# A change to a kernel

A Trainium2 kernel in raw Bass. Each change is traced through the code before it is run; then its result is given, and at the end why.

## The inputs

From the reference program:

~~~python
kernel_name = 'mk_early_fusion_d2_tok_img256_r4_ecc6dc'
~~~

The reference program's inputs, by name, type and shape:

~~~text
x: float32 [8, 1, 1024, 64]
txt: float32 [8, 32, 64]
L0_tok_d_gamma_batched: float32 [1024, 1024]
L0_tok_Wq: float32 [64, 64]
L0_tok_bq: float32 [64]
L0_tok_Wk: float32 [64, 64]
L0_tok_bk: float32 [64]
L0_tok_Wv: float32 [64, 64]
L0_tok_bv: float32 [64]
L0_tok_Wo: float32 [64, 64]
L0_tok_bo: float32 [64]
L0_tok_prelu_a: float32 []
L0_attn_qkv_w: float32 [64, 192]
L0_attn_qkv_b: float32 [192]
L0_attn_proj_w: float32 [64, 64]
L0_attn_proj_b: float32 [64]
L0_attn_rpb_table: float32 [127, 8]
L0_ffn_gate_w: float32 [64, 16]
L0_ffn_gate_b: float32 [16]
L0_ffn_w1: float32 [16, 64, 128]
L0_ffn_b1: float32 [16, 128]
L0_ffn_w2: float32 [16, 128, 64]
L0_ffn_b2: float32 [16, 64]
L0_ffn_gamma: float32 [64]
L0_ffn_beta: float32 [64]
L1_attn_Wq: float32 [64, 64]
L1_attn_Wkv: float32 [128, 64]
L1_attn_Wproj: float32 [64, 64]
L1_attn_bproj: float32 [64]
L1_ffn_ln1_w: float32 [64]
L1_ffn_ln2_w: float32 [64]
L1_ffn_wq: float32 [64, 64]
L1_ffn_wk: float32 [32, 64]
L1_ffn_wv: float32 [32, 64]
L1_ffn_wo: float32 [64, 64]
L1_ffn_router_w: float32 [8, 64]
L1_ffn_w1: float32 [8, 170, 64]
L1_ffn_w2: float32 [8, 64, 170]
L1_ffn_w3: float32 [8, 170, 64]
~~~

## The kernel

This version passes the check below. Parts that the changes do not touch are left out, as marked.

~~~python
from contextlib import ExitStack
import numpy as np
import concourse.bass as bass
from concourse import mybir
F32 = mybir.dt.float32
BF16 = mybir.dt.bfloat16
U32 = mybir.dt.uint32
ALU = mybir.AluOpType
ACT = mybir.ActivationFunctionType
AX = mybir.AxisListType
P = 128
B = 8
TX = 1024
TT = 32
N = TX + TT
C = 64
NT = 9
FULL = 8
NPAD = NT * P
BANK = 512
# ... lines 21 to 24 left out
class Names:
    def __init__(self, nc, ctx, const, stage):
        self.nc, self.ctx, self.const, self.stage = nc, ctx, const, stage
        self.side = ("left", "right")[const["building"] % 2]
    def sb(self, name, shape, dt=F32):
        return self.ctx.enter_context(self.nc.sbuf_tensor(f"{self.stage}_{name}", shape, dt, side=self.side))
    def sems(self, *names):
        held, made = self.const["held"][self.const["building"]]
        new = [held.enter_context(self.nc.semaphore(f"{self.stage}_{n}")) for n in names]
        made.extend(new)
        return new
    def pool_dma(self, const, n):
        return [const["ctx"].enter_context(self.nc.semaphore(f"{self.stage}_pool_dma{i}")) for i in range(n)]
# ... lines 38 to 92 left out
    parts = const["early"].get((no + 1, who), {})
    if slot in parts:
# ... lines 95 to 106 left out
def apart(eng, const):
    eng.sem_inc(const["passed"], 1)
def build_constants(pool, const):
    zeroed, made = const["zeroed"], const["made"]
    pool.memset(const["eye"][:, :], 0.0).then_inc(zeroed, 1)
    pool.memset(const["eye16"][:, :], 0.0).then_inc(zeroed, 1)
    pool.wait_ge(zeroed, 2)
# ... lines 114 to 116 left out
def at_least(eng, sem, value):
    if not isinstance(value, int) or value > 0:
        eng.wait_ge(sem, value)
def by_two(eng, step):
    step(0, 0, True, False)
    for it in range(0, (B - 2) // 2):
        for u in range(2):
            step(it * 2 + (1 + u), (1 + u) % 2, False, False)
    step(B - 1, (B - 1) % 2, False, True)
# ... lines 126 to 131 left out
def arrived(eng, sems, b, par, n=1):
    eng.wait_ge(sems[par], (b // 2 + 1) * 16 * n if isinstance(b, int) else (b - par) * 8 * n + 16 * n)
def token_mix(nc, a, const, ps, h_out):
    nt = FULL
# ... lines 136 to 138 left out
    place = {"activate": 1, "y_turn": 2, "x_turn": 3, "qk": 5, "v": 9, "rest": 7, "stack": 10}
    ACC, SIDE = (2, 3), (5, 6, 7)
    QK_BANK, V_BANK = (7, 5, 6, 7), 5
    with ExitStack() as ctx:
        nm = Names(nc, ctx, const, "mix")
        gam = nm.sb("gam", [P, nt, TX])
        gamT = nm.sb("gamT", [P, nt, TX])
# ... lines 146 to 154 left out
        x = nm.sb("x", [P, 2, nt, C])
        xrest = nm.sb("xrest", [P, nt, C])
        xs = nm.sb("xs", [P, nt, 4, C], BF16)
        x1 = nm.sb("x1", [P, TX], BF16)
        x2 = nm.sb("x2", [P, TX], BF16)
        hi2 = nm.sb("hi2", [P, 2, BANK], BF16)
        rest2 = nm.sb("rest2", [P, 4, BANK])
        mid2 = nm.sb("mid2", [P, 2, BANK], BF16)
        q1 = nm.sb("q1", [P, 2, TX], BF16)
        q2 = nm.sb("q2", [P, 2, TX], BF16)
        kA = nm.sb("kA", [P, 2, TX], BF16)
# ... lines 166 to 176 stand in the diff
                 "yt_mm", "res_made", "stored", "txt_out")
        S = dict(zip(names, nm.sems(*names)))
        x_in = nm.sems("x_in0", "x_in1")
        gam_in = nm.sems("gam_in0", "gam_in1")
        GT = (*range(0, NS, 2), *range(1, NS, 2))
        block = const["block"]
        h_img = h_out.rearrange("(b n) c -> b n c", n=N)
        def beside(b, par, first, last, n, end_parts, front_parts):
            for at, part in end_parts:
                if at == n and not first:
                    part(b - 1, 1 - par)
# ... lines 188 to 204 left out
        def _(sp):
            enter(sp, const, "sp")
            def load(b, par):
                sp.dma_start(x[:, par, :, :], a["x"][bass.ds(b, 1), 0].rearrange("b (t p) c -> p (b t) c", p=P))\
                    .then_inc(x_in[par], 16)
            load(0, 0)
            for i in range(nt):
                sp.dma_start(gam[:, i, :], a["L0_tok_d_gamma_batched"][i * P:(i + 1) * P, :]).then_inc(gam_in[i // 4], 16)
# ... lines 213 to 217 left out
            sp.wait_ge(S["rest_made"], 1)
            load(2, 0)
            sp.dma_start(h_img[:, TX:N, :], a["txt"]).then_inc(S["txt_out"], 16)
            for it in range(0, (B - 4) // 2):
                for u in range(2):
                    b = it * 2 + u
                    store(b)
                    sp.wait_ge(S["rest_made"], b + 2)
                    load(b + 3, (u + 1) % 2)
            sp.wait_ge(S["rest_made"], B - 2)
# ... lines 228 to 233 left out
        def _(pool):
            enter(pool, const, "pool")
            def front(b, par):
                pool.wait_ge(S["hi_made"], b + 1)
                pool.tensor_tensor(xrest[:, :, :], x[:, par, :, :], xs[:, :, 0, :], ALU.subtract).then_inc(S["rest_made"], 1)
                pool.wait_ge(S["mid_made"], b + 1)
                pool.tensor_tensor(xs[:, :, 2, :], xrest[:, :, :], xs[:, :, 1, :], ALU.subtract).then_inc(S["low_made"], 1)
# ... lines 241 to 306 left out
            def step(b, par, first, last):
                for n in range(NS):
                    scores(b, par, n + 2, last)
                    if n % 2:
                        weigh(b, par, n // 2)
                    beside(b, par, first, last, n, end_parts, front_parts)
# ... lines 313 to 344 left out
        def _(act):
# ... lines 346 to 359 left out
            def front(b, par):
# ... lines 361 to 366 left out
                def mid(i):
                    act.wait_ge(S["qrest_made"], b * 4 + i + 1)
                    dst = mid2[:, i, :] if i < 2 else kB[:, par, (i % 2) * BANK:(i % 2 + 1) * BANK]
                    act.activation(dst, rest2[:, i, :], ACT.Identity).then_inc(S["qmid_made"], 1)
                for i in range(4):
                    act.wait_ge(S["qk_mm"], b * 4 + i + 1)
                    dst = hi2[:, i, :] if i < 2 else kA[:, par, (i % 2) * BANK:(i % 2 + 1) * BANK]
# ... lines 374 to 388 left out
            def step(b, par, first, last):
                if not first:
                    end(b - 1, 1 - par)
                    end_rows(b - 1, 1 - par)
                if not last:
                    front(b + 1, 1 - par)
                if b + 2 < B:
                    split(b + 2, par)
# ... lines 397 to 423 left out
        def _(dve):
            enter(dve, const, "dve")
            def rest(i):
                def part(b, par):
                    dve.wait_ge(S["qhi_made"], b * 4 + i + 1)
                    src = hi2[:, i, :] if i < 2 else kA[:, par, (i % 2) * BANK:(i % 2 + 1) * BANK]
# ... lines 430 to 447 left out
            def values(b, par):
                dve.wait_ge(S["v_mm"], b + 1)
                dve.tensor_tensor(v[:, par, :, :], ps[:, V_BANK, :].rearrange("p (t c) -> p t c", c=C),
                                  bv[:, :].unsqueeze(1).broadcast_to([P, nt, C]), ALU.add).then_inc(S["v_made"], 1)
            def activate(b, par):
                dve.wait_ge(S["y_cp"], b + 1)
                dve.tensor_scalar(neg[:, :], y[:, :], 0.0, slope[:, 0:1], ALU.min, ALU.mult).then_inc(S["neg_made"], 1)
                dve.wait_ge(S["neg_made"], b + 1)
                at_least(dve, S["yt_mm"], b)
                dve.scalar_tensor_tensor(yact[:, :], y[:, :], 0.0, neg[:, :], ALU.max, ALU.add).then_inc(S["y_act"], 1)
# ... lines 458 to 460 left out
            def step(b, par, first, last):
                for n in range(NS):
                    dve.wait_ge(S["s_mm"], b * NS + n + 1)
                    at_least(dve, S["pv_mm"], b * nt + n // 2 - 1)
                    dve.tensor_tensor(g[:, n % 4, :], ps[:, n % 2, :], gamT[:, n // 2, (n % 2) * BANK:(n % 2 + 1) * BANK],
                                      ALU.mult).then_inc(S["g_made"], 1)
                    beside(b, par, first, last, n, end_parts, front_parts)
# ... lines 468 to 470 left out
            dve.tensor_tensor(wr[:, :], wf[:, :], wA[:, :], ALU.subtract).then_inc(S["wr_made"], 1)
            dve.wait_ge(S["wb_made"], 1)
            dve.tensor_tensor(wC[C:P, :], wr[C:P, :], wB[C:P, :], ALU.subtract).then_inc(S["wc_made"], 1)
# ... lines 474 to 480 left out
            for i in range(4):
                rest(i)(0, 0)
# ... lines 483 to 492 left out
            by_two(dve, step)
# ... lines 494 to 497 left out
def ln_scale(dve, stats, var, rstd, sq, sems, k, n):
    var_made, root_made, rstd_made = sems
    dve.tensor_scalar(var[:, 0:n], stats[:, 0:n, 1], LN_EPS, None, ALU.add).then_inc(var_made, 1)
    dve.wait_ge(root_made, k + 1)
    dve.reciprocal(rstd[:, 0:n], sq[:, 0:n]).then_inc(rstd_made, 1)
def heads_prep(nc, a, const, ps, h_in, qt_d, kt_d, v_d, vt_d):
    H, D = 8, 8
    R = 64
    with ExitStack() as ctx:
        nm = Names(nc, ctx, const, "pre")
        h = nm.sb("h", [P, 2, NT, C])
        bst = nm.sb("bst", [P, NT, 6])
        stats = nm.sb("stats", [P, NT, 2])
# ... lines 511 to 524 stand in the diff
        t126r = nm.sb("t126r", [P, 2, H])
        (w_in, w_scaled, zeroed, ones_set, t_in, t_split, consts_set, st_made, agg_made, var_made, tail_set, half_set,
         rstd_made, xn_made, xt_mm, xt_cp, qkv_mm, hi_made, rest_made, qmid_made, kmid_made, low_made, qt_mm, qt_cp, kt_cp,
         tail_cp, vt_made, q_out, k_out, vt_out) = nm.sems(
            "w_in", "w_scaled", "zeroed", "ones_set", "t_in", "t_split", "consts_set", "st_made", "agg_made",
            "var_made", "tail_set", "half_set", "rstd_made", "xn_made", "xt_mm", "xt_cp", "qkv_mm", "hi_made", "rest_made",
# ... lines 531 to 536 stand in the diff
        def tiles(m):
            return 2 if m < NB - 1 else 1
        def parts(x, m, slot0, n, step=1):
            t = x[:, 2 * m:2 * m + tiles(m), :].rearrange("p t (h r) -> p (t h) r", r=R)
            t = t[:, :, (1 + slot0) * D:7 * D].rearrange("p a (s d) -> p a s d", d=D)
            return t[:, :, 0:(n - 1) * step + 1:step, :]
        arrived_rows = const["ready_of"][const["building"] - 1]
        def ready(sp, b):
            for x in (q_out, k_out, vt_out):
                sp.wait_ge(x, 16 * (b + 1))
            sp.wait_ge(v_out[b % 2], 16 * (b // 2 + 1))
        const["ready_of"][const["building"]] = ready
        def load(sp, b, par):
            arrived_rows(sp, b)
            src = h_b[bass.ds(b, 1), :, :]
            sp.dma_start(h[:, par, 0:FULL, :], src[:, 0:TX, :].rearrange("b (t p) c -> p (b t) c", p=P)).then_inc(h_in_s[par], 16)
            for r in (0, TT):
                sp.dma_start(h[r:r + TT, par, FULL, :], src[:, TX:N, :].rearrange("b n c -> (b n) c")).then_inc(h_in_s[par], 16)
        def measure(dve, b, par):
            arrived(dve, h_in_s, b, par, 3)
            for t in range(NT):
                st = dve.bn_stats(bst[:, t, :], h[:, par, t, :])
            st.then_inc(st_made, 1)
            dve.wait_ge(st_made, b + 1)
            apart(dve, const)
            for t in range(NT):
                st = dve.bn_aggr(stats[:, t, :], bst[:, t, :])
            st.then_inc(agg_made, 1)
            dve.wait_ge(agg_made, b + 1)
            dve.tensor_scalar(var[:, :], stats[:, :, 1], LN_EPS, None, ALU.add).then_inc(var_made, 1)
# ... lines 567 to 575 stand in the diff
            sp.dma_start(w[0:C, :], a["L0_attn_qkv_w"]).then_inc(w_in, 16)
            sp.dma_start(w[C:C + 1, :], a["L0_attn_qkv_b"].rearrange("(o c) -> o c", o=1)).then_inc(w_in, 16)
            sp.dma_start(t126[:, :], a["L0_attn_rpb_table"][126:127, :].broadcast_to([P, H])).then_inc(t_in, 16)
            load(sp, 1, 1)
        const["early"][const["building"], "dve"] = {1: lambda dve: measure(dve, 0, 0), 2: lambda dve: norm(dve, 0, 0)}
        yield fetch
        @block.sync
# ... lines 583 to 668 stand in the diff
                    if c >= 3:
                        if c % 2:
                            pe.wait_ge(qt_cp, b * 4 + (c - 3) // 2 + 1)
# ... lines 672 to 719 stand in the diff
                                        ps[s * TT:(s + 1) * TT, 3 + NB - 1, 2 * C:3 * C]
                                        .rearrange("p (h d) -> p h d", d=D)[:, s:H:2, :], ACT.Identity)
# ... lines 722 to 803 stand in the diff
    stage = "cau"
    U = 4
    PPB = kt_d.shape[1]
    pairs = B * PPB
    RM = 96
    MR = 8
    D = 16
    DV = D + 1
    RING, MRING, QT = 4, 3, 3
    groups = []
    for t in range(3):
# ... lines 815 to 821 left out
    group_of = [n for n, (_, g) in enumerate(groups) for _ in g]
    third_last = [max(n for n, (t, _) in enumerate(groups) if t == x) for x in range(3)]
    maxes = []
    for j in range(FULL):
        n = -(-(j + 1) * P // BANK)
# ... lines 827 to 830 left out
    side = ([("max", 1, m) for m in range(AHEAD, NM)] + [("max", 2, m) for m in range(BETWEEN)]
            + [("turn", 1, w) for w in range(QT)] + [("max", 2, m) for m in range(BETWEEN, AHEAD)])
    assert len(side) % MRING == 0
    cut = [len(side) * c // NU for c in range(NU + 1)]
    with ExitStack() as ctx:
        nm = Names(nc, ctx, const, stage)
        qT = nm.sb("qT", [P, U, 2, N], BF16)
        kT = nm.sb("kT", [P, U, N], BF16)
# ... lines 839 to 848 left out
        (set_up, mpart_set, ms_set, mask_set, s_mm, p_made, pv_mm, o_cp, mx_mm, mx_red, m_row, m_hi, m_r1, m_mid, c_made,
         t_mm, t_cp) = nm.sems(
# ... lines 851 to 853 left out
        loads = nm.sems("load0", "load1", "load2", "load3")
# ... lines 855 to 870 left out
        def load(sp, it, u):
            bi, pp = pair_of(it, u)
            if pp == 0:
                arrived_heads(sp, (it * U + u) // PPB)
            for dst, src in ((qT[:, u, :, :], qt_d[bi, pp].rearrange("b w p n -> p (b w) n")),
                             (kT[:, u, :], kt_d[bi, pp].rearrange("b p n -> (b p) n")),
                             (v[:, u, :, :, :], v_d[bi, pp].rearrange("b p (t s d) -> (b p) t s d", t=NT, s=2)),
                             (vt[:, u, :, :], vt_d[bi].rearrange("b p (h d) -> (b p) h d", d=32)[:, 2 * pp:2 * pp + 2, :])):
                sp.dma_start(dst, src).then_inc(loads[u], 16)
# ... lines 880 to 895 left out
        def _(pool):
# ... lines 897 to 905 left out
            def step(it):
                for u in range(U):
                    pool.wait_ge(o_cp, (it * U + u + 1) * 3)
                    for g in range(4):
                        s, par = g // 2, g % 2
                        bi, pp = pair_of(it, u)
                        r = (2 * pp + s) * DV
                        dst = o_d[bi, par, r:r + DV, :].rearrange("b p n -> (b p) n")
                        pool.dma_start(dst, o[32 * g:32 * g + DV, u % 2, :]).then_inc(stored[u % 2], 16)
# ... lines 915 to 917 left out
        def _(pe):
# ... lines 919 to 948 left out
            def turn(w, slot):
                bank = ps[:, 4 + slot, :].bitcast(BF16)
                if w == QT - 1:
                    mm = pe.transpose(bank[:, 0:2 * TT], ms[0:2 * TT, FULL, 0:P], eye[0:2 * TT, 0:2 * TT])
                else:
                    for t in range(FULL):
                        mm = pe.transpose(bank[:, t * P:(t + 1) * P], ms[:, t, w * P:(w + 1) * P], eye[:, :])
                mm.then_inc(t_mm, 1)
            def side_step(it, u, pos, last):
# ... lines 958 to 960 left out
                k, slot = it * U + u, (u + ahead) % U
# ... lines 962 to 1106 left out
            def step(it, last):
                for u in range(U - 1 if last else U):
                    make(it * U + u + 1, (u + 1) % U)
# ... lines 1110 to 1112 left out
def attend_heads(nc, a, const, ps, qt_d, kt_d, v_d, vt_d, o_d, corner):
# ... lines 1114 to 1117 left out
    D = 8
    DV = D + 1
# ... lines 1120 to 1134 left out
    cut = [len(side) * c // NU for c in range(NU + 1)]
    with ExitStack() as ctx:
        nm = Names(nc, ctx, const, stage)
        qT = nm.sb("qT", [P, U, N], BF16)
        mz = nm.sb("mz", [P, 2, NT, P], BF16)
        kT = nm.sb("kT", [P, U, N], BF16)
# ... lines 1141 to 1225 left out
        def _(pool):
# ... lines 1227 to 1231 left out
            def step(it):
                for u in range(U):
                    pool.wait_ge(o_cp, (it * U + u + 1) * 3)
                    for g in range(4):
                        s, par = g // 2, g % 2
                        r = (2 * u + s) * DV
                        dst = o_d[bass.ds(it, 1), par, r:r + DV, :].rearrange("b p n -> (b p) n")
                        pool.dma_start(dst, o[32 * g:32 * g + DV, u % 2, :]).then_inc(stored[u % 2], 16)
# ... lines 1240 to 1242 left out
        def _(pe):
# ... lines 1244 to 1276 left out
            def turn(w, u, pos):
# ... lines 1278 to 1285 left out
            def side_step(it, u, pos, last):
# ... lines 1287 to 1289 left out
                k, slot = it * U + u, (u + ahead) % U
# ... lines 1291 to 1442 left out
            def step(it, last):
                for u in range(U - 1 if last else U):
                    make(it * U + u + 1)
# ... lines 1446 to 1449 left out
def project(nc, a, const, ps, stage, heads, D, o_d, w_in_d, bias_d, res_d, h_out, least=None):
    NO = o_d.shape[1]
    DV = D + 1
    HR = heads * DV
    OB, RB = 3, 4
    with ExitStack() as ctx:
        nm = Names(nc, ctx, const, stage)
# ... lines 1457 to 1464 left out
        res = nm.sb("res", [P, RB, NT, C])
# ... lines 1466 to 1479 left out
        parts = ((0, C), (C, HR))
        arrived_heads = const["ready_of"][const["building"] - 1]
        def load(eng, b):
            arrived_heads(eng, b)
            at_least(eng, S["sum_made" if NO == 2 else "ot_mm"], b - OB + 1)
            for r0, r1 in parts:
                eng.dma_start(o[r0:r1, b % OB, :, :], o_d[bass.ds(b, 1), :, r0:r1, :].rearrange("b e r n -> r (b e) n"))\
                    .then_inc(o_in[b % OB], 16)
# ... lines 1488 to 1557 left out
        def _(pe):
            enter(pe, const, "pe")
            def front(b, par):
# ... lines 1561 to 1565 left out
                for t in range(NT):
                    src = osum[:, par, t * P:t * P + rows(t)] if NO == 2 else o[:, b % OB, 0, t * P:t * P + rows(t)]
# ... lines 1568 to 1570 left out
            def turn(b, par):
# ... lines 1572 to 1665 left out
def moe(nc, a, const, ps, stage, relu, E, h_in, outer, h_out, gate_w, gate_b, norm_w, w1_d, b1_d, w3_d, w2_d, b2_d,
# ... lines 1667 to 1683 left out
    with ExitStack() as ctx:
        nm = Names(nc, ctx, const, stage)
# ... lines 1686 to 1699 left out
        stats = nm.sb("stats", [P, MT, 2])
        var = nm.sb("var", [P, MT])
        half = nm.sb("half", [P, MT])
        rstd = nm.sb("rstd", [P, MT])
        cen = nm.sb("cen", [P, MT, C])
        xn = nm.sb("xn", [P, 2, MT, C])
# ... lines 1706 to 1734 left out
        res = nm.sb("res", [P, MT, C])
# ... lines 1736 to 1744 left out
        WB, SIDE, ACC = 4, 6, 7
# ... lines 1746 to 1772 left out
        def load(sp, k, par):
            arrived_rows(sp, ((k + 1) * MN - 1) // N)
            for s in range(2):
                sp.dma_start(tiles_of(h[:, par, :, :], s), rows_of(h_in, k, s)).then_inc(h_sem[par], 16)
# ... lines 1777 to 1801 left out
        def norm(dve, j, par):
# ... lines 1803 to 1806 left out
                dve.tensor_tensor(xn[:, par, :, :], cen[:, :, :], scale, ALU.mult).then_inc(S["xn_made"], 1)
            else:
                dve.tensor_tensor(cen[:, :, :], h[:, par, :, :], scale, ALU.mult).then_inc(S["cen_made"], 1)
# ... lines 1810 to 1875 left out
        def _(pool):
# ... lines 1877 to 1888 left out
            def root(j, par):
                pool.wait_ge(S["var_made"], j + 1)
                pool.tensor_tensor(rstd[:, :], var[:, :], half[:, :], ALU.pow).then_inc(S["rstd_made"], 1)
# ... lines 1892 to 1907 left out
            def step(k, par, first, last):
                for n in range(NH):
                    beside(k, par, first, last, n, end_parts, route_parts)
                    if last and n == 7:
                        early(pool, const, "pool", 1)
# ... lines 1913 to 2069 left out
        def _(dve):
            enter(dve, const, "dve")
            def top_(j, par):
                made(dve, j, "lg_mm")
                got = ps[:, SIDE, 0:MT * E].rearrange("p (t e) -> p t e", e=E)
# ... lines 2075 to 2174 left out
            def step(k, par, first, last):
                for n in range(NH):
                    m, r = hr(n), (par * NH + n) % RING
                    src, bank = act1, WB
                    dve.wait_ge(S["act_made"], k * NH + n + 1)
                    dve.wait_ge(S["wb_mm"], k * NH + n + 1)
                    if not relu:
# ... lines 2182 to 2185 left out
                        src, bank = sw, 2
# ... lines 2187 to 2214 left out
def expert_units(nc, a, const, ps, stage, h_in, outer, h_out, gate_w, norm_w, w1_d, w3_d, w2_d, sel_d):
    E, EP, E3 = 8, 4, 24
    UN = 3 * EP
# ... lines 2218 to 2234 left out
    with ExitStack() as ctx:
        nm = Names(nc, ctx, const, stage)
# ... lines 2237 to 2248 left out
        rstd = nm.sb("rstd", [P, MT])
        cen = nm.sb("cen", [P, MT, C])
        xn = nm.sb("xn", [P, 2, MT, C])
# ... lines 2252 to 2274 left out
        res = nm.sb("res", [P, MT, C])
# ... lines 2276 to 2288 left out
        def at(step, offset):
            j, rest = divmod(step - offset, UN)
# ... lines 2291 to 2304 left out
        def load(sp, j, par):
            arrived_rows(sp, (j * 2 * EN + 2 * en(j) - 1) // N)
            for s in range(2):
                sp.dma_start(tiles_of(h[:, par, :, :], j, s), rows_of(h_in, j, s)).then_inc(h_sem[par], 16)
        def stats(dve, j):
# ... lines 2310 to 2351 left out
        def _(pool):
# ... lines 2353 to 2360 left out
            def norm(j):
# ... lines 2362 to 2393 left out
        def _(pe):
# ... lines 2395 to 2429 left out
            def first(n):
# ... lines 2431 to 2602 left out
def linear_attn(nc, a, const, ps, h_in, o_d):
    H, D = 8, 8
    DV = D + 1
    with ExitStack() as ctx:
        nm = Names(nc, ctx, const, "lin")
        h = nm.sb("h", [P, 2, NT, C])
        bst = nm.sb("bst", [P, NT, 6])
        stats = nm.sb("stats", [P, NT, 2])
        var = nm.sb("var", [P, NT])
        half = nm.sb("half", [P, NT])
        rstd = nm.sb("rstd", [P, NT])
        xn = nm.sb("xn", [P, NT, C])
# ... lines 2615 to 2640 left out
        def load(sp, b, par):
            arrived_rows(sp, b)
            bi = bass.ds(b, 1)
            sp.dma_start(h[:, par, 0:FULL, :], h_b[bi, 0:TX, :].rearrange("b (t p) c -> p (b t) c", p=P)).then_inc(h_sem[par], 16)
            sp.dma_start(h[0:TT, par, FULL, :], h_b[bi, TX:N, :].rearrange("b n c -> (b n) c")).then_inc(h_sem[par], 16)
        def made(dve, k, name):
            dve.wait_ge(S[name], k + 1)
        def measure(dve, b, par):
# ... lines 2649 to 2659 left out
        def norm(dve, b, par):
            made(dve, b, "rstd_made")
            at_least(dve, S["xt_mm"], b * 3)
            for t in range(NT):
                dve.tensor_scalar(xn[:, t, :], h[:, par, t, :], stats[:, t, 0:1], rstd[:, t:t + 1], ALU.subtract,
                                  ALU.mult).then_inc(S["xn_made"], 1)
        def root(pool, b):
            pool.wait_ge(S["var_made"], b + 1)
            pool.tensor_tensor(rstd[:, :], var[:, :], half[:, :], ALU.pow).then_inc(S["rstd_made"], 1)
            pool.wait_ge(S["rstd_made"], b + 1)
# ... lines 2670 to 2690 left out
            def step(b, par, more):
                if more:
                    sp.wait_ge(S["xn_made"], (b + 1) * NT)
                    load(sp, b + 2, par)
# ... lines 2695 to 2711 left out
            def turn(b):
                for t in range(NT):
                    pe.wait_ge(S["xn_made"], b * NT + t + 1)
                    apart(pe, const)
                    mm = pe.transpose(ps[0:C, 3 + t // 4, (t % 4) * P:(t % 4) * P + rows(t)], xn[0:rows(t), t, :],
                                      const["eye"][0:rows(t), 0:rows(t)])
                    if t % 4 == 3 or t == NT - 1:
                        mm.then_inc(S["xt_mm"], 1)
# ... lines 2720 to 2751 left out
            def copy_turned(b):
                at_least(act, S["q_mm"], b * 3)
                for c in range(3):
                    n = min(4 * P, N - 4 * c * P)
                    act.wait_ge(S["xt_mm"], b * 3 + c + 1)
                    act.activation(xT[:, 4 * c * P:4 * c * P + n], ps[0:C, 3 + c, 0:n], ACT.Identity)\
                        .then_inc(S["xt_cp"], 1)
# ... lines 2759 to 2814 left out
def causal_prep(nc, a, const, ps, h_in, u_d, qt_d, kt_d, v_d, vt_d):
    HQ, HK, D = 4, 2, 16
    HR = HQ + HK
    with ExitStack() as ctx:
        nm = Names(nc, ctx, const, "cpr")
        h = nm.sb("h", [P, 2, NT, C])
        bst = nm.sb("bst", [P, NT, 6])
        stats = nm.sb("stats", [P, NT, 2])
# ... lines 2823 to 2825 left out
        rstd = nm.sb("rstd", [P, 2, NT])
# ... lines 2827 to 2829 left out
        xn = nm.sb("xn", [P, NT, C])
        nw = nm.sb("nw", [C, 1])
        cen = nm.sb("cen", [P, NT, C])
# ... lines 2833 to 2842 left out
        qs = nm.sb("qs", [P, NT, HQ, P], BF16)
        ks = nm.sb("ks", [P, NT, HK, P], BF16)
        qT = nm.sb("qT", [P, 2, HQ, N], BF16)
        kT = nm.sb("kT", [P, 2, HK, N], BF16)
# ... lines 2847 to 2860 left out
        XT, QKV, TURN = 0, 2, 5
# ... lines 2862 to 2869 left out
        def slots(x, slot0, n, step=1):
# ... lines 2871 to 2878 left out
        def load(sp, b, par):
            arrived_rows(sp, b)
            bi = bass.ds(b, 1)
            sp.dma_start(h[:, par, 0:FULL, :], h_b[bi, 0:TX, :].rearrange("b (t p) c -> p (b t) c", p=P)).then_inc(h_sem[par], 16)
            for r in (0, TT):
                sp.dma_start(h[r:r + TT, par, FULL, :], h_b[bi, TX:N, :].rearrange("b n c -> (b n) c")).then_inc(h_sem[par], 16)
# ... lines 2885 to 3030 left out
            def root(b):
                act.wait_ge(S["var_made"], b + 1)
                act.activation(sq[:, 0, :], var[:, 0, :], ACT.Sqrt).then_inc(S["root_made"], 1)
# ... lines 3034 to 3208 left out
    tiles = -(-hidden // P)
# ... lines 3210 to 3217 left out
    rest = np.zeros((rows_, experts_, C), np.float32)
# ... lines 3219 to 3258 left out
def program(nc, a, out):
    with ExitStack() as ctx:
        ps = ctx.enter_context(nc.psum_tensor("ps", [P, 8, BANK], F32))
        const = {
            "eye": ctx.enter_context(nc.sbuf_tensor("eye", [P, P], F32)),
            "eye16": ctx.enter_context(nc.sbuf_tensor("eye16", [P, P], BF16)),
            "ctx": ctx,
            "passed": ctx.enter_context(nc.semaphore("passed")),
            "tidied": ctx.enter_context(nc.semaphore("tidied")),
            "zeroed": ctx.enter_context(nc.semaphore("cst_zeroed")),
            "made": ctx.enter_context(nc.semaphore("cst_made")),
# ... lines 3270 to 3275 left out
        qt_d = dram("qt_d", [B, 4, P, N], BF16)
        kt_d = dram("kt_d", [B, 4, P, N], BF16)
# ... lines 3278 to 3336 left out
~~~

## The check

Each version is built for the chip and then run in the instruction-level simulator with its race detector on. The run must end, and the outputs must be finite and agree with the reference within bounds. A version can fail by a data race, a semaphore race, a deadlock, NaN or inf, wrong values, a read of memory that it has not written, or a refusal by the build. The simulator fills memory that was never written with NaN and refuses most reads of bytes that still belong to an earlier tile.

## Change 1, to the kernel above

~~~diff
--- before.py
+++ after.py
@@ -166,11 +166,9 @@
         kB = nm.sb("kB", [P, 2, TX], BF16)
         kC = nm.sb("kC", [P, 2, TX], BF16)
         v = nm.sb("v", [P, 2, nt, C])
-        g = nm.sb("g", [P, 4, BANK])
-        y = nm.sb("y", [P, BANK])
-        neg = nm.sb("neg", [P, BANK])
-        yact = nm.sb("yact", [P, BANK])
-        res = nm.sb("res", [P, nt, C])
+        g = gam[:, 0:2, :].rearrange("p a (b n) -> p (a b) n", b=2)
+        y, neg = gam[:, 2, 0:BANK], gam[:, 2, BANK:2 * BANK]
+        yact, res = gam[:, 3, 0:BANK], gam[:, 3, BANK:2 * BANK].rearrange("p (t c) -> p t c", c=C)
         names = ("w_in", "gt_mm", "gt_cp", "gt_cp_act", "wv_mm", "wv_cp", "wa_made", "wr_made", "wb_made", "wc_made",
                  "hi_made", "rest_made", "mid_made", "low_made", "xt_mm", "xt_cp", "qk_mm", "qhi_made", "qrest_made",
                  "qmid_made", "stacks_made", "v_mm", "v_made", "s_mm", "g_made", "pv_mm", "y_cp", "neg_made", "y_act",
@@ -511,14 +509,15 @@
         var = nm.sb("var", [P, NT])
         half = nm.sb("half", [P, NT])
         rstd = nm.sb("rstd", [P, NT])
+        cen = nm.sb("cen", [P, NT, C])
         xn = nm.sb("xn", [P, NT, C])
         xT = nm.sb("xT", [C + 1, NPAD])
         w = nm.sb("w", [C + 1, 3 * C])
-        qs = nm.sb("qs", [P, NT, H * R], BF16)
-        ks = nm.sb("ks", [P, NT, H * R], BF16)
+        qs, ks = ([x[:, i, :, :] for i in range(2)] for x in (nm.sb("qs", [P, 2, NT, H * R], BF16),
+                                                              nm.sb("ks", [P, 2, NT, H * R], BF16)))
         rest = nm.sb("rest", [P, 5, 2, 2 * C])
         qT = nm.sb("qT", [P, 4, N], BF16)
-        kT = nm.sb("kT", [P, 4, N], BF16)
+        kT = nm.sb("kT", [P, 2, 4, N], BF16)
         v = nm.sb("v", [P, 2, H // 2, NT, 2, D + 1])
         vt = nm.sb("vt", [64, H, D + 1])
         t126 = nm.sb("t126", [P, H])
@@ -531,6 +530,7 @@
             "qmid_made", "kmid_made", "low_made", "qt_mm", "qt_cp", "kt_cp", "tail_cp", "vt_made", "q_out", "k_out", "vt_out")
         h_in_s = nm.sems("h_in0", "h_in1")
         v_out = nm.sems("v_out0", "v_out1")
+        cen_made, stack_zeroed = nm.sems("cen_made", "stack_zeroed")
         block = const["block"]
         h_b = h_in.rearrange("(b n) c -> b n c", n=N)
         NB = 5
@@ -567,9 +567,11 @@
         def norm(dve, b, par):
             dve.wait_ge(rstd_made, b + 1)
             at_least(dve, xt_mm, b * 3)
-            for t in range(NT):
-                dve.tensor_scalar(xn[:, t, :], h[:, par, t, :], stats[:, t, 0:1], rstd[:, t:t + 1], ALU.subtract,
-                                  ALU.mult).then_inc(xn_made, 1)
+            dve.tensor_tensor(cen[:, :, :], h[:, par, :, :], stats[:, :, 0:1].broadcast_to([P, NT, C]), ALU.subtract)\
+                .then_inc(cen_made, 1)
+            dve.wait_ge(cen_made, b + 1)
+            dve.tensor_tensor(xn[:, :, :], cen[:, :, :], rstd[:, :].unsqueeze(2).broadcast_to([P, NT, C]), ALU.mult)\
+                .then_inc(xn_made, 1)
         def fetch(sp):
             sp.wait_ge(tail_set, 1)
             load(sp, 0, 0)
@@ -583,86 +585,93 @@
         def _(sp):
             enter(sp, const, "sp")
             first_loads(sp, const)
-            sp.wait_ge(xn_made, NT)
-            load(sp, 2, 0)
-            def step(b, par):
-                if b == 3:
+            for b in range(2):
+                sp.wait_ge(cen_made, b + 1)
+                load(sp, b + 2, b)
+            def store_turned(b, par):
+                sp.wait_ge(qt_cp, b * 4 + 4)
+                apart(sp, const)
+                sp.wait_ge(tail_cp, b * 2 + 2)
+                sp.dma_start(qt_d[bass.ds(b, 1)].rearrange("b u p n -> p (b u) n"), qT[:, :, :]).then_inc(q_out, 16)
+                sp.wait_ge(kt_cp, b * 4 + 4)
+                sp.dma_start(kt_d[bass.ds(b, 1)].rearrange("b u p n -> p (b u) n"), kT[:, par, :, :]).then_inc(k_out, 16)
+            for b in range(B):
+                par = b % 2
+                if b == 4:
                     ahead(sp, const)
-                if b + 3 < B:
-                    sp.wait_ge(xn_made, (b + 2) * NT)
-                    load(sp, b + 3, 1 - par)
+                if b > 0:
+                    store_turned(b - 1, 1 - par)
                 sp.wait_ge(hi_made, (b + 1) * NB)
                 sp.wait_ge(vt_made, b + 1)
                 sp.dma_start(v_d[bass.ds(b, 1)].rearrange("b p n -> (b p) n"),
                              v[:, par, :, :, :, :].rearrange("p u t s d -> p (u t s d)")).then_inc(v_out[par], 16)
                 sp.dma_start(vt_d[bass.ds(b, 1)].rearrange("b p n -> p (b n)"), vt[:, :, :].rearrange("p h d -> p (h d)")).then_inc(vt_out, 16)
-                sp.wait_ge(qt_cp, b * 4 + 4)
-                apart(sp, const)
-                sp.wait_ge(tail_cp, b * 2 + 2)
-                sp.dma_start(qt_d[bass.ds(b, 1)].rearrange("b u p n -> p (b u) n"), qT[:, :, :]).then_inc(q_out, 16)
-                sp.wait_ge(kt_cp, b * 4 + 4)
-                sp.dma_start(kt_d[bass.ds(b, 1)].rearrange("b u p n -> p (b u) n"), kT[:, :, :]).then_inc(k_out, 16)
-            for b in range(B):
-                step(b, b % 2)
+                if b + 4 < B:
+                    sp.wait_ge(cen_made, b + 3)
+                    load(sp, b + 4, par)
+            store_turned(B - 1, (B - 1) % 2)
         @block.gpsimd
         def _(pool):
             enter(pool, const, "pool")
             pool.memset(h[:, :, FULL, :], 0.0).then_inc(tail_set, 1)
             pool.memset(half[:, :], -0.5).then_inc(half_set, 1)
-            pool.memset(qs[:, :, :], 0.0).then_inc(zeroed, 1)
-            pool.memset(ks[:, :, :], 0.0).then_inc(zeroed, 1)
+            for x in (*qs, *ks):
+                pool.memset(x, 0.0).then_inc(stack_zeroed, 1)
             pool.wait_ge(half_set, 1)
             def root(b):
                 pool.wait_ge(var_made, b + 1)
                 pool.tensor_tensor(rstd[:, :], var[:, :], half[:, :], ALU.pow).then_inc(rstd_made, 1)
                 pool.wait_ge(rstd_made, b + 1)
+            pool.memset(v[:, :, :, :, :, D:D + 1].rearrange("p b u t s o -> p (b u t s) o"), 1.0).then_inc(ones_set, 1)
+            pool.wait_ge(stack_zeroed, 4)
+            for i in range(2):
+                pool.memset(ks[i].rearrange("p t (h r) -> p t h r", r=R)[:, :, :, 0:3], 1.0).then_inc(ones_set, 1)
+                pool.memset(qs[i].rearrange("p t (h r) -> p t h r", r=R)[:, :, :, 3:6], 1.0).then_inc(ones_set, 1)
             root(0)
-            pool.wait_ge(zeroed, 4)
-            pool.memset(v[:, :, :, :, :, D:D + 1].rearrange("p b u t s o -> p (b u t s) o"), 1.0).then_inc(ones_set, 1)
-            qh = qs[:, :, :].rearrange("p t (h r) -> p t h r", r=R)
-            kh = ks[:, :, :].rearrange("p t (h r) -> p t h r", r=R)
-            pool.memset(kh[:, :, :, 0:3], 1.0).then_inc(ones_set, 1)
-            pool.memset(qh[:, :, :, 3:6], 1.0).then_inc(ones_set, 1)
-            pool.wait_ge(ones_set, 5)
+            pool.wait_ge(ones_set, 7)
             tidy(pool, const)
             root(1)
             for b in range(0, B):
+                if b == 0:
+                    root(2)
                 for m in range(NB):
                     n = tiles(m)
                     pool.wait_ge(rest_made, b * 2 * NB + 2 * m + 1)
                     apart(pool, const)
                     src = rest[:, m, 0, 0:n * C].rearrange("p (a d) -> p a d", d=D)
-                    pool.tensor_copy(parts(qs, m, 3, 2), src.unsqueeze(2).broadcast_to([P, n * H, 2, D]))\
+                    pool.tensor_copy(parts(qs[b % 2], m, 3, 2), src.unsqueeze(2).broadcast_to([P, n * H, 2, D]))\
                         .then_inc(qmid_made, 1)
-                if b + 2 < B:
-                    root(b + 2)
                 pool.wait_ge(qmid_made, (b + 1) * NB)
+                if b + 3 < B:
+                    root(b + 3)
         @block.tensor
         def _(pe):
             enter(pe, const, "pe")
-            pe.wait_ge(zeroed, 4)
+            pe.wait_ge(zeroed, 2)
             pe.wait_ge(w_in, 32)
             pe.wait_ge(w_scaled, 1)
-            pe.wait_ge(consts_set, 3)
+            pe.wait_ge(consts_set, 6)
             def turn(b):
-                at_least(pe, tail_cp, b * 2 - 2)
-                at_least(pe, kt_cp, b * 4 - 4)
+                at_least(pe, tail_cp, (b - 2) * 2)
+                at_least(pe, qt_cp, (b - 2) * 4)
+                at_least(pe, kt_cp, (b - 2) * 4)
+                pe.wait_ge(xn_made, b + 1)
                 for c in range(3):
                     for t in range(4 * c, min(4 * c + 4, NT)):
-                        pe.wait_ge(xn_made, b * NT + t + 1)
-                        apart(pe, const)
                         mm = pe.transpose(ps[0:C, c, (t % 4) * P:(t % 4 + 1) * P], xn[:, t, :], const["eye"][:, :])
                     mm.then_inc(xt_mm, 1)
-            def step(b, par, first, last):
+            def heads(b):
                 for m in range(NB):
                     pe.wait_ge(xt_cp, b * 3 + m // 2 + 1)
+                    at_least(pe, rest_made, (b - 1) * 2 * NB + 2 * m + 2 if b else 0)
+                    if m == NB - 1:
+                        at_least(pe, vt_made, b)
                     for t in range(2 * m, 2 * m + tiles(m)):
                         mm = pe.matmul(ps[:, 3 + m, (t % 2) * 3 * C:(t % 2 + 1) * 3 * C], xT[:, t * P:(t + 1) * P],
                                        w[:, :], start=True, stop=True)
                     mm.then_inc(qkv_mm, 1)
-                if not last:
-                    turn(b + 1)
-                    pe.wait_ge(xt_cp, b * 3 + 6)
+            def stacks(b, par):
+                at_least(pe, xt_cp, min(b + 3, B) * 3)
                 pe.wait_ge(low_made, (b + 1) * 2 * NB)
                 bank = [ps[:, i, :].bitcast(BF16) for i in range(3)]
                 for c in range(9):
@@ -672,48 +681,62 @@
                         else:
                             pe.wait_ge(kt_cp, b * 4 + (c - 3) // 2 + 1)
                     if c < 8:
-                        src, u = (ks if c % 2 else qs), c // 2
+                        src, u = (ks[par] if c % 2 else qs[par]), c // 2
                         for t in range(FULL):
                             mm = pe.transpose(bank[c % 3][:, t * P:(t + 1) * P], src[:, t, u * P:(u + 1) * P],
                                               const["eye16"][:, :])
                     else:
                         apart(pe, const)
-                        for s, src in enumerate((qs, ks)):
+                        for s, src in enumerate((qs[par], ks[par])):
                             for u in range(4):
                                 o = (4 * s + u) * TT
                                 mm = pe.transpose(bank[c % 3][:, o:o + TT], src[0:TT, FULL, u * P:(u + 1) * P],
                                                   const["eye16"][0:TT, 0:TT])
                     mm.then_inc(qt_mm, 1)
             turn(0)
-            by_two(pe, step)
+            heads(0)
+            turn(1)
+            for b in range(B):
+                if b + 1 < B:
+                    heads(b + 1)
+                if b + 2 < B:
+                    turn(b + 2)
+                stacks(b, b % 2)
         @block.scalar
         def _(act):
             enter(act, const, "act")
-            act.wait_ge(ones_set, 5)
+            act.wait_ge(ones_set, 7)
             def copy_turned(b, chunks=range(3)):
                 at_least(act, qkv_mm, b * NB)
                 for c in chunks:
                     n = min(4, NT - 4 * c) * P
                     act.wait_ge(xt_mm, b * 3 + c + 1)
                     act.activation(xT[0:C, 4 * c * P:4 * c * P + n], ps[0:C, c, 0:n], ACT.Identity).then_inc(xt_cp, 1)
-            def step(b, par, first, last):
-                at_least(act, qt_mm, b * 9)
-                if not first:
-                    at_least(act, v_out[par], b // 2 * 16)
+            def high(b, par, m):
+                n = tiles(m)
+                act.wait_ge(qkv_mm, b * NB + m + 1)
+                for j in range(n):
+                    for s, (x, slot0, step) in enumerate(((qs[par], 0, 1), (ks[par], 1, 2))):
+                        src = ps[:, 3 + m, j * 3 * C + s * C:j * 3 * C + (s + 1) * C].rearrange("p (h d) -> p h d", d=D)
+                        dst = parts(x, m, slot0, 3, step)[:, j * H:(j + 1) * H, :, :]
+                        act.activation(dst, src.unsqueeze(2).broadcast_to([P, H, 3, D]), ACT.Identity)
+                src = ps[:, 3 + m, 0:n * 3 * C].rearrange("p (t c) -> p t c", c=3 * C)[:, :, 2 * C:3 * C]\
+                    .rearrange("p t (u s d) -> p t u s d", s=2, d=D)
+                for s in range(2):
+                    mm = act.activation(v[:, par, :, 2 * m:2 * m + n, s, 0:D].rearrange("p u t d -> p t u d"),
+                                        src[:, :, :, s, :], ACT.Identity)
+                mm.then_inc(hi_made, 1)
+            def copy_keys(b, par, u):
+                at_least(act, k_out, (b - 1) * 16)
+                act.wait_ge(qt_mm, b * 9 + 2 * u + 2)
+                act.activation(kT[:, par, u, 0:TX], ps[:, (2 * u + 1) % 3, :].bitcast(BF16), ACT.Identity).then_inc(kt_cp, 1)
+            def step(b, par):
+                at_least(act, qt_mm, (b - 1) * 9)
+                at_least(act, v_out[par], b // 2 * 16)
                 for m in range(NB):
-                    n = tiles(m)
-                    act.wait_ge(qkv_mm, b * NB + m + 1)
-                    for j in range(n):
-                        for s, (x, slot0, step) in enumerate(((qs, 0, 1), (ks, 1, 2))):
-                            src = ps[:, 3 + m, j * 3 * C + s * C:j * 3 * C + (s + 1) * C].rearrange("p (h d) -> p h d", d=D)
-                            dst = parts(x, m, slot0, 3, step)[:, j * H:(j + 1) * H, :, :]
-                            act.activation(dst, src.unsqueeze(2).broadcast_to([P, H, 3, D]), ACT.Identity)
-                    src = ps[:, 3 + m, 0:n * 3 * C].rearrange("p (t c) -> p t c", c=3 * C)[:, :, 2 * C:3 * C]\
-                        .rearrange("p t (u s d) -> p t u s d", s=2, d=D)
-                    for s in range(2):
-                        mm = act.activation(v[:, par, :, 2 * m:2 * m + n, s, 0:D].rearrange("p u t d -> p t u d"),
-                                            src[:, :, :, s, :], ACT.Identity)
-                    mm.then_inc(hi_made, 1)
+                    high(b, par, m)
+                    if b > 0 and m < 4:
+                        copy_keys(b - 1, 1 - par, m)
                 act.wait_ge(vt_out, b * 16)
                 for s in range(2):
                     mm = act.activation(vt[s * TT:(s + 1) * TT, s:H:2, 0:D],
@@ -722,82 +745,95 @@
                 mm.then_inc(vt_made, 1)
                 for m in range(NB):
                     n = tiles(m)
-                    if not last and 1 <= m < 4:
-                        copy_turned(b + 1, (m - 1,))
                     act.wait_ge(rest_made, b * 2 * NB + 2 * m + 2)
                     src = rest[:, m, 1, 0:n * C].rearrange("p (a d) -> p a d", d=D)
-                    act.activation(parts(ks, m, 2, 2, 2), src.unsqueeze(2).broadcast_to([P, n * H, 2, D]), ACT.Identity)\
+                    act.activation(parts(ks[par], m, 2, 2, 2), src.unsqueeze(2).broadcast_to([P, n * H, 2, D]), ACT.Identity)\
                         .then_inc(kmid_made, 1)
-                act.wait_ge(k_out, b * 16)
-                for u in range(4):
-                    act.wait_ge(qt_mm, b * 9 + 2 * u + 2)
-                    act.activation(kT[:, u, 0:TX], ps[:, (2 * u + 1) % 3, :].bitcast(BF16), ACT.Identity).then_inc(kt_cp, 1)
+                if b + 2 < B:
+                    copy_turned(b + 2)
             copy_turned(0)
-            by_two(act, step)
+            copy_turned(1)
+            for b in range(B):
+                step(b, b % 2)
+            for u in range(4):
+                copy_keys(B - 1, (B - 1) % 2, u)
         @block.vector
         def _(dve):
             enter(dve, const, "dve")
             not_early(dve, const, "dve")
             dve.memset(vt[:, :, :], 0.0).then_inc(zeroed, 1)
             dve.memset(xT[C:C + 1, :], 1.0).then_inc(zeroed, 1)
-            dve.wait_ge(zeroed, 4)
+            dve.wait_ge(zeroed, 2)
             for s in range(2):
                 dve.memset(vt[s * TT:(s + 1) * TT, s:H:2, D:D + 1], 1.0).then_inc(ones_set, 1)
             dve.wait_ge(w_in, 32)
             dve.tensor_scalar(w[:, 0:C], w[:, 0:C], float(D) ** -0.5, None, ALU.mult).then_inc(w_scaled, 1)
             dve.wait_ge(t_in, 16)
-            dve.wait_ge(ones_set, 5)
-            kh = ks[:, :, :].rearrange("p t (h r) -> p t h r", r=R)
+            dve.wait_ge(ones_set, 7)
+            kh = [x.rearrange("p t (h r) -> p t h r", r=R) for x in ks]
             src = t126[:, :]
             for i in range(3):
-                dve.tensor_copy(kh[:, :, :, 3 + i:4 + i], src.unsqueeze(1).unsqueeze(3).broadcast_to([P, NT, H, 1]))\
-                    .then_inc(consts_set, 1)
-                dve.wait_ge(consts_set, i + 1)
+                for x in kh:
+                    dve.tensor_copy(x[:, :, :, 3 + i:4 + i], src.unsqueeze(1).unsqueeze(3).broadcast_to([P, NT, H, 1]))\
+                        .then_inc(consts_set, 1)
+                dve.wait_ge(consts_set, 2 * i + 2)
                 if i < 2:
-                    dve.tensor_tensor(t126r[:, i, :], src, kh[:, 0, :, 3 + i], ALU.subtract).then_inc(t_split, 1)
+                    dve.tensor_tensor(t126r[:, i, :], src, kh[0][:, 0, :, 3 + i], ALU.subtract).then_inc(t_split, 1)
                     dve.wait_ge(t_split, i + 1)
                     src = t126r[:, i, :]
             def low(b, m):
                 n = tiles(m)
-                for s, (x, got, slot, has) in enumerate(((qs, 5, 5, 3), (ks, 0, 0, 2))):
+                for s, (x, got, slot, has) in enumerate(((qs[b % 2], 5, 5, 3), (ks[b % 2], 0, 0, 2))):
                     dve.wait_ge((qmid_made, kmid_made)[s], b * NB + m + 1)
                     dve.tensor_tensor(parts(x, m, slot, 1)[:, :, 0, :],
                                       rest[:, m, s, 0:n * C].rearrange("p (a d) -> p a d", d=D),
                                       parts(x, m, has, 1)[:, :, 0, :], ALU.subtract).then_inc(low_made, 1)
-            def step(b, par, first, last):
+            def difference(b, par, m):
+                n = tiles(m)
+                dve.wait_ge(hi_made, b * NB + m + 1)
+                if m == NB - 1:
+                    dve.wait_ge(vt_made, b + 1)
+                for s, (x, has) in enumerate(((qs[par], 0), (ks[par], 1))):
+                    at_least(dve, low_made, (b - 1) * 2 * NB + 2 * m + s + 1)
+                    got = ps[:, 3 + m, 0:n * 3 * C].rearrange("p (t c) -> p t c", c=3 * C)[:, :, s * C:(s + 1) * C]
+                    dve.tensor_tensor(rest[:, m, s, 0:n * C].rearrange("p (t h d) -> p t h d", t=n, d=D),
+                                      got.rearrange("p t (h d) -> p t h d", d=D),
+                                      parts(x, m, has, 1)[:, :, 0, :].rearrange("p (t h) d -> p t h d", t=n),
+                                      ALU.subtract).then_inc(rest_made, 1)
+            def copy_queries(b, u):
+                dve.wait_ge(q_out, b * 16)
+                dve.wait_ge(qt_mm, b * 9 + 2 * u + 1)
+                dve.tensor_copy(qT[:, u, 0:TX], ps[:, (2 * u) % 3, :].bitcast(BF16)).then_inc(qt_cp, 1)
+            def copy_last(b, par):
+                dve.wait_ge(qt_mm, b * 9 + 9)
+                at_least(dve, k_out, (b - 1) * 16)
+                for s, x in enumerate((qT, kT[:, par, :, :])):
+                    dve.tensor_copy(x[:, :, TX:N], ps[:, 2, :].bitcast(BF16)[:, s * 4 * TT:(s + 1) * 4 * TT]
+                                    .rearrange("p (u n) -> p u n", u=4)).then_inc(tail_cp, 1)
+            def step(b, par):
+                for m in range(NB):
+                    if b > 0 and m < 4:
+                        copy_queries(b - 1, m)
+                    if b > 0 and m == 4:
+                        copy_last(b - 1, 1 - par)
+                    difference(b, par, m)
+                if b == 0:
+                    measure(dve, 2, 0)
                 if b + 2 < B:
-                    measure(dve, b + 2, par)
-                for m in range(NB):
-                    n = tiles(m)
-                    dve.wait_ge(hi_made, b * NB + m + 1)
-                    if m == NB - 1:
-                        dve.wait_ge(vt_made, b + 1)
-                    for s, (x, has) in enumerate(((qs, 0), (ks, 1))):
-                        at_least(dve, low_made, (b - 1) * 2 * NB + 2 * m + s + 1)
-                        got = ps[:, 3 + m, 0:n * 3 * C].rearrange("p (t c) -> p t c", c=3 * C)[:, :, s * C:(s + 1) * C]
-                        dve.tensor_tensor(rest[:, m, s, 0:n * C].rearrange("p (t h d) -> p t h d", t=n, d=D),
-                                          got.rearrange("p t (h d) -> p t h d", d=D),
-                                          parts(x, m, has, 1)[:, :, 0, :].rearrange("p (t h) d -> p t h d", t=n),
-                                          ALU.subtract).then_inc(rest_made, 1)
+                    norm(dve, b + 2, par)
                 for m in range(NB):
                     low(b, m)
-                dve.wait_ge(q_out, b * 16)
-                for u in range(4):
-                    dve.wait_ge(qt_mm, b * 9 + 2 * u + 1)
-                    dve.tensor_copy(qT[:, u, 0:TX], ps[:, (2 * u) % 3, :].bitcast(BF16)).then_inc(qt_cp, 1)
-                    if u == 3 and b + 2 < B:
-                        norm(dve, b + 2, par)
-                dve.wait_ge(qt_mm, b * 9 + 9)
-                dve.wait_ge(k_out, b * 16)
-                for s, x in enumerate((qT, kT)):
-                    dve.tensor_copy(x[:, :, TX:N], ps[:, 2, :].bitcast(BF16)[:, s * 4 * TT:(s + 1) * 4 * TT]
-                                    .rearrange("p (u n) -> p u n", u=4)).then_inc(tail_cp, 1)
+                if b + 3 < B:
+                    measure(dve, b + 3, 1 - par)
                 if b in (4, 5, 6):
                     early(dve, const, "dve", b - 3)
             measure(dve, 1, 1)
             norm(dve, 1, 1)
             for b in range(B):
-                step(b, b % 2, b == 0, b == B - 1)
+                step(b, b % 2)
+            for u in range(4):
+                copy_queries(B - 1, u)
+            copy_last(B - 1, (B - 1) % 2)
         yield ready
 MASKED = -1e30
 def attend_causal(nc, a, const, ps, qt_d, kt_d, v_d, vt_d, o_d):
~~~

### Trace

1. Hunks in order.
 - Mix: `g`, `y`, `neg`, `yact`, `res` become views of `gam[:, 0:4, :]`.
 - Pre tiles: `cen` is new, `qs`/`ks` are doubled, and `kT` becomes `[P, 2, 4, N]`.
 - Semaphores: `cen_made` and `stack_zeroed` are added.
 - `norm`: two whole-tile operations replace nine.
 - SP: `store_turned(b - 1)` is moved ahead of the v store of b, and loads run up to b+4.
 - Pool: new set-up counts, and `root` runs one batch further ahead.
 - PE: `turn`, `heads`, `stacks`, skewed over PSUM banks 0-2 and 3-7.
 - ACT and DVE: the copies of batch b-1 are interleaved with the work of batch b.

2. Are the views over `gam` safe? `gam` is [P, 8, 1024] in F32. `g` takes rows 0-1 as 4 x 512, `y` and `neg` take row 2, and `yact` and `res` take row 3. `GT` lists even numbers before odd. The transposing loop and its waits are left out. The first `g` write waits on `s_mm` and reads `gamT`, which is made from `gam`. The printed lines show no early write, but the exact ordering is unseen.

3. Space, in bytes per partition.
 - Visible mix tiles: `gam` and `gamT` 65536, `x` 4096, `xrest` 2048, `xs` 4096, `x1`/`x2` 4096, `hi2` 2048, `rest2` 8192, `mid2` 2048, five q/k tiles 20480, `v` 4096. The sum is 116736.
 - Pre: `h` 4608, small statistics 396, `cen`+`xn` 4608, `xT` 4608, `w` 768, `qs`+`ks` 36864, `rest` 5120, `qT` 8448, `kT` 16896, `v` 5184, the rest 384. The sum is 87884.
 - With the two identities (768) the total is 205388. The Trainium skill's SBUF page leaves about 208 KiB, so about 7,400 remain for the left-out weight tiles of mix. No overflow is shown.

4. Set-up counts. `ones_set` gets 1 + 4 from Pool and 2 from DVE, which is 7. `stack_zeroed` gets 4, `zeroed` gets 2 from DVE, and `consts_set` gets 3 x 2 = 6. Could the early `norm(0)` block? It needs `rstd_made` 1. Pool issues `root(0)` before `pool.wait_ge(ones_set, 7)`, and only that wait needs DVE's later memsets. No cycle arises.

5. `norm`. `cen` is written, `dve.wait_ge(cen_made, b + 1)` orders the read, and `xn` waits for `xt_mm` b*3. The broadcasts [P, NT, 1] to [P, NT, C] are legal SBUF inputs. `stats` is rewritten by the next `measure` only after `cen_made`. `root(b + 3)` waits for `var_made` b+4, which DVE produces after `norm(b + 2)` has read `rstd`, in queue order.

6. Loads. SP issues load(2) after `cen_made` 1 and load(3) after 2. In iteration b it issues load(b+4) after `cen_made` b+3, so `norm(b + 2)` has finished with that `h` slot. For b=0, `measure(2)` needs load 2, which SP issues before its loop. This closes.

7. PE and PSUM. The order is turn 0, heads 0, turn 1, heads 1, turn 2, stacks 0, and so on.
 - turn(1) follows heads(0), which waited for `xt_cp` 3, so banks 0-2 had been copied out.
 - turn(2) follows heads(1), which waited for `xt_cp` 6.
 - stacks(0) waits for `xt_cp` 9 and `low_made` 10. ACT's `copy_turned(2)` ends step 0 and does not need stacks(0).
 - turn(3) waits for `tail_cp` 2, `qt_cp` 4 and `kt_cp` 4, which means stacks(0) has been drained.
 - heads(b) in banks 3-7 waits for the previous `rest_made`, and for `vt_made` in bank 7.
 - Within stacks, chunk c waits for the copy of c-3. Chunk 8 waits for the third key copy, which was made from bank 2.
 No conflict or cycle is found.

8. Stacks buffers. `high(b)` rewrites `qs[par]` after `qt_mm` (b-1)*9, when stacks(b-2) is complete. `rest` is rewritten after the previous `low_made`, and low itself waits for `qmid_made` and `kmid_made`. After the loops batch 7 is drained with `copy_keys` on ACT, `copy_queries` and `copy_last` on DVE, and `store_turned` on SP. This closes.

9. Output semaphores. `qT` is single: `copy_queries(b)` waits for `q_out` b*16, so the store of b-1 has landed before the store of b can be issued. At most one `q_out` store is in flight. `vt` behaves likewise through `act.wait_ge(vt_out, b * 16)`. `v` has two slots and two semaphores, `v_out[par]`.

10. `kT` now has two slots. Does one `k_out` still suffice? Both users wait one batch looser: `at_least(act, k_out, (b - 1) * 16)` in `copy_keys` and `at_least(dve, k_out, (b - 1) * 16)` in `copy_last`. Every store does `.then_inc(k_out, 16)`. By hand:
 - Store 0 is issued after `kt_cp` 4 and `tail_cp` 2.
 - `copy_keys(1)` and `copy_last(1)` wait for `k_out` at 0, which is no wait, so slot 1 fills while store 0 may still be running.
 - SP issues store 1 after `qt_cp` 8, `tail_cp` 4 and `kt_cp` 8. None of these needs k store 0 to finish.
 - `copy_keys(2)` then waits for `k_out` >= 16 before rewriting slot 0. Stores 0 and 1 can both be counting there, and 16 can be made of increments of both.

11. Does anything else order k store 0 before k store 1? `copy_queries(1)` waits for `q_out` 16, which is the q store of batch 0, a separate DMA issued ahead of the k store. `vt_out` and `v_out` belong to other DMAs. The SP queue gives no help: the Trainium skill's DMA page says that completion is not FIFO per issuing engine, and that two DMAs in flight on one semaphore let a wait pass before the earlier one has landed. The middle trip is the same: when store b is issued only stores up to b-2 are known done, so the wait for 16*b is ambiguous between stores b-1 and b. `ready` in the next stage waits on the same count.

12. Weighing. The fault is that a double-buffered `kT` is guarded by one counting semaphore, with two stores in flight. The missing order is structural rather than a matter of unlucky timing, and it is met first at the wait for 16 in batch 2. Its consequence, an overwrite of `kT[:, 0]` under a running store, is the same fault seen as a data race, but the ambiguous wait comes first. Space and the left-out mix lines remain smaller doubts. The forecast is a semaphore race on `k_out`.

Verdict before the run: it fails with a semaphore race (chance of passing: 17 in 100).

### Result

The version passed the check. It also gave the right result on a Trainium2 chip.

## Why change 1 passed

A near version deadlocked:

~~~text
DeadlockException: Deadlock detected!
simulate(): machine quiescent with 18 timeline(s) still parked — deadlock:
  core 0 I-2489: parked on SemWait { wait: SyncWait { sync_type: semaphore, id: 169, ant_name: Some("pre_qt_cp"), wait_mode: sem_ge_imm, wait_value: Some(4), wait_reg: None }, receive_overhead_ns: 0 }
  core 0 I-2643: parked on SemWait { wait: SyncWait { sync_type: semaphore, id: 164, ant_name: Some("pre_rest_made"), wait_mode: sem_ge_imm, wait_value: Some(11), wait_reg: None }, receive_overhead_ns: 8 }
[cut]
~~~

From that version to this one:

~~~diff
--- before.py
+++ after.py
@@ -653,7 +653,7 @@
             pe.wait_ge(consts_set, 6)
             def turn(b):
-                at_least(pe, tail_cp, (b - 1) * 2)
-                at_least(pe, qt_cp, (b - 1) * 4)
-                at_least(pe, kt_cp, (b - 1) * 4)
+                at_least(pe, tail_cp, (b - 2) * 2)
+                at_least(pe, qt_cp, (b - 2) * 4)
+                at_least(pe, kt_cp, (b - 2) * 4)
                 pe.wait_ge(xn_made, b + 1)
                 for c in range(3):
~~~

The deciding place is the PE order in the loop: `turn(b + 2)` stands before `stacks(b, b % 2)`. The code sets the rule: a stream cannot wait for copies of work it issues later. `turn` waits at `(b - 2)`, so turn(2) asks for none of these copies and turn(3) asks for `qt_cp` 4, made from stacks(0). Banks 0-2 stay safe because heads(b-1) first waits for the preceding turn's `xt_cp` copies, and the `(b - 2)` waits of turn(b) cover the copies of stacks(b-3), the last stacks issued before it.

With `(b - 1)`, turn(2) needs `tail_cp` 2, which only stacks(0), behind it, can lead to. The message fits: `pre_qt_cp` 4 is likely SP in `store_turned(0)`, and `pre_rest_made` 11 likely Pool at b=1, m=0, since DVE sits in `copy_queries(0, 0)` on `qt_mm` 1. PE's own line is not among those shown.

The single `k_out` also holds. SP issues the k store of b-2 before the vt store of b-1. ACT passes `act.wait_ge(vt_out, b * 16)` in step(b), before `copy_keys(b)` in step(b+1). By the Trainium skill's DMA page a semaphore increment lands after every earlier write of its SDMA engine; 128 and 64 partitions both give 16 engines. So `(b - 1) * 16` is already met by the right stores.

The trace in hindsight. Step 11 went wrong: "`vt_out` and `v_out` belong to other DMAs." It took a wait on another DMA's semaphore to order nothing, and used only the skill's statements that completion is not FIFO and that a wait on a shared semaphore can pass early. The same page makes increments strongly ordered per engine, across queues. By hand: SP issues k store 0, then vt store 1; ACT waits for `vt_out` 32 in step(2); `copy_keys(2)` comes in step(3). DVE inherits this through `vt_made` 3 before `copy_last(2)`.

Step 10's claim that 16 "can be made of increments of both" is therefore false at that wait: store 1 may be running, but store 0 has already supplied its 16. The "middle trip" in step 11 fails likewise. Step 12's missing order and its overwrite of slot 0 do not follow, and the version has no such fault. Step 7 correctly found no cycle: its wait of turn(3) for stacks(0) is the offset `(b - 2)`, and stacks(0) is issued before turn(3).

To carry over. When a buffer is doubled but its store semaphore stays single, check whether each reuse already follows a full wait on a later DMA of the same queue spread over the same engines; when a stream is skewed, check that no wait needs work issued later on that stream.
